# A change to a kernel

A Trainium2 kernel in raw Bass. Each change is traced through the code before it is run; then its result is given, and at the end why.

## The inputs

From the reference program:

~~~python
kernel_name = 'mk_gnn_preln_d2_gnn_r8_f19c20'
~~~

The reference program's inputs, by name, type and shape:

~~~text
x: float32 [6250, 128]
src: int32 [206250]
dst: int32 [206250]
edge_attr_64: float32 [206250, 64]
L0_gnn_W1: float32 [128, 128]
L0_gnn_b1: float32 [128]
L0_gnn_W2: float32 [128, 128]
L0_gnn_b2: float32 [128]
L1_gnn_u: float32 [64, 64]
L1_gnn_w1: float32 [256, 256]
L1_gnn_b1: float32 [256]
L1_gnn_w2: float32 [256, 256]
L1_gnn_b2: float32 [256]
L1_gnn_w3: float32 [256, 128]
L1_gnn_b3: float32 [128]
~~~

## The kernel

This version passes the check below. Parts that the changes do not touch are left out, as marked.

~~~python
from contextlib import ExitStack
import concourse.bass as bass
from concourse import mybir
ALU = mybir.AluOpType
ACT = mybir.ActivationFunctionType
AX = mybir.AxisListType
F32 = mybir.dt.float32
F16 = mybir.dt.float16
I32 = mybir.dt.int32
I16 = mybir.dt.int16
P = 128
N, F = 6250, 128
E = 206250
HI = -(-N // P)
NP = HI * P
TAIL = N - (HI - 1) * P
WN = 8
NW = NP // WN
WC = 3
WSLOTS = WC * P
MV = WN * HI
GW = 8
GN = GW * WN
NG = NW // GW
BG = 7
NB = NG // BG
BN = BG * GN
HG = HI // BG
AC = 19
ASLOTS = AC * P
EF = 64
EPR, EPC = 125, 1650
PADC = 1622
EP = E + P * PADC
SB = 7
SR = 512
NSR = -(-E // SR)
BIG = 8192.0
SC1 = 4096.0
TOP = 16384.0
EPS = 1e-5
ROUNDS = -(-E // WSLOTS) + 1
def build(nc, x, src, dst, attr, W1, b1, W2, b2, u, w1, c1, w2, c2, w3, c3, out):
    with ExitStack() as top:
        def sb(name, shape, dt, ctx=top):
            return ctx.enter_context(nc.sbuf_tensor(name, shape, dt))
        def ps(name, shape, ctx):
            return ctx.enter_context(nc.psum_tensor(name, shape, F32))
        def sem(name, ctx=top):
            return ctx.enter_context(nc.semaphore(name))
        def scratch(name, shape, dt):
            return nc.dram_tensor(name, shape, dt, kind="Internal").ap()
        ql_d = scratch("ql_d", (EP, 2), F32)
        dst_d = scratch("dst_d", (EP,), I16)
        first_d = scratch("first_d", (NP + P,), F32)
        win_d = scratch("win_d", (NW + WN,), F32)
        dis_d = scratch("dis_d", (NP,), F32)
        hT_d = scratch("hT_d", (F, NP), F32)
        h1T_d = scratch("h1T_d", (F, NP), F32)
        adj_d = scratch("adj_d", (P, HI, NP), F16)
        agg_d = scratch("agg_d", (EF, NP), F32)
        ident = sb("ident", [P, P], F32)
        ones = sb("ones", [1, P], F32)
        dis = sb("dis", [P, HI], F32)
        winf = sb("winf", [P, NW + WN], F32)
        win_i = sb("win_i", [1, NW], I32)
        rounds_i = sb("rounds_i", [1, 2], I32)
        iota_mv = sb("iota_mv", [P, MV], F16)
        iota_lo = sb("iota_lo", [P, P, WC], F16)
        wcode = sb("wcode", [P, NW], F32)
        g_hi = sb("g_hi", [P, HI, F], F16)
        g_lo = sb("g_lo", [P, HI, F], F16)
        inv = sb("inv", [P, 1], F32)
        class Chain:
            def __init__(self, eng, s):
                self.eng, self.s, self.n = eng, s, 0
            def step(self, ins):
                self.n += 1
                ins.then_inc(self.s, 1)
            def wait(self):
                self.eng.wait_ge(self.s, self.n)
            def link(self, ins):
                self.step(ins)
                self.wait()
            def reuse(self, k, depth):
                if k >= depth:
                    self.eng.wait_ge(self.s, self.n - depth + 1)
        s_gate = sem("s_gate")
        def gate(eng, s, value):
            eng.wait_ge(s, value)
            eng.sem_inc(s_gate, 1)
        def inverse_root(ch, y, root, d, t):
            ch.link(nc.vector.reciprocal(y, root))
            ch.link(nc.vector.tensor_tensor(t, y, y, ALU.mult))
            ch.link(nc.vector.tensor_tensor(t, t, d, ALU.mult))
            ch.link(nc.vector.tensor_scalar(t, t, -0.5, 1.5, ALU.mult, ALU.add))
            ch.link(nc.vector.tensor_tensor(y, y, t, ALU.mult))
        TB = 4
        BATCH = [(k, min(TB, HI - k)) for k in range(0, HI, TB)]
        def load_nodes(sp, tile, s):
            sp.dma_start(tile[:, 0:HI - 1, :], x[0:(HI - 1) * P, :].rearrange("(c p) f -> p c f", p=P)).then_inc(s, 16)
            sp.dma_start(tile[0:TAIL, HI - 1, :], x[(HI - 1) * P:N, :]).then_inc(s, 16)
        def layer_norm_relu(ch, act_root, v, t, m, r, w, y):
            def wide(a):
                return a[:, :].unsqueeze(2).to_broadcast([P, HI, F])
            ch.link(nc.vector.tensor_reduce(m[:, :], v[:, :, :], AX.X, ALU.add))
            ch.link(nc.vector.tensor_scalar(m[:, :], m[:, :], 1.0 / F, None, ALU.mult))
            ch.link(nc.vector.tensor_tensor(v[:, :, :], v[:, :, :], wide(m), ALU.subtract))
            ch.link(nc.vector.tensor_tensor(t[:, :, :], v[:, :, :], v[:, :, :], ALU.mult))
            ch.link(nc.vector.tensor_reduce(m[:, :], t[:, :, :], AX.X, ALU.add))
            ch.link(nc.vector.tensor_scalar(m[:, :], m[:, :], 1.0 / F, EPS, ALU.mult, ALU.add))
            act_root()
            inverse_root(ch, y[:, :], r[:, :], m[:, :], w[:, :])
            ch.link(nc.vector.tensor_tensor(v[:, :, :], v[:, :, :], wide(y), ALU.mult))
            ch.link(nc.vector.tensor_scalar(v[:, :, :], v[:, :, :], 0.0, None, ALU.max))
        operand_ctx = top.enter_context(ExitStack())
        h = sb("h", [P, HI, F], F32, operand_ctx)
        t = sb("h_t", [P, HI, F], F32, operand_ctx)
        with ExitStack() as ph:
            src_i = sb("src_i", [EPR, EPC], I32, ph)
            dst_i = sb("dst_i", [EPR, EPC], I32, ph)
            hi_i = sb("hi_i", [EPR, EPC], I32, ph)
            ql = sb("ql", [EPR, EPC, 2], F32, ph)
            dst16 = sb("dst16", [EPR, EPC], I16, ph)
            qlpad = sb("qlpad", [P, PADC], F32, ph)
            dstpad = sb("dstpad", [P, PADC], I16, ph)
            rel = sb("rel", [P, P], F32, ph)
            tgt = sb("tgt", [P, HI], F32, ph)
            heads_i = sb("heads_i", [1, NSR], I16, ph)
            heads = sb("heads", [1, NSR], F32, ph)
            heads_b = sb("heads_b", [P, NSR], F32, ph)
            rows = sb("rows", [P, HI, SR], I16, ph)
            cmp = sb("cmp", [P, 4, SR], F16, ph)
            cnt = sb("cnt", [P, HI], F32, ph)
            cnt2 = sb("cnt2", [P, HI], F32, ph)
            row_i = sb("row_i", [P, HI], I32, ph)
            firstT = sb("firstT", [HI, P], F32, ph)
            nextT = sb("nextT", [HI, P], F32, ph)
            disT = sb("disT", [HI, P], F32, ph)
            rootT = sb("rootT", [HI, P], F32, ph)
            tmpT = sb("tmpT", [HI, P], F32, ph)
            winT = sb("winT", [HI, P // WN], F32, ph)
            endc = sb("endc", [1, P], F32, ph)
            cap = sb("cap", [1, 2, ROUNDS], F32, ph)
            len_w = sb("len_w", [1, NW], F32, ph)
            len_g = sb("len_g", [1, NG], F32, ph)
            mx = sb("mx", [1, 2], F32, ph)
            rnd = sb("rnd", [1, 2], F32, ph)
            m, r, w, y = (sb(f"ln1_{n}", [P, HI], F32, ph) for n in "mrwy")
            heads_p = ps("heads_p", [P, 512], ph)
            firstT_p = ps("firstT_p", [HI, P], ph)
            dis_p = ps("dis_p", [P, HI], ph)
            s_edges = sem("s_edges", ph)
            s_iota = sem("s_iota", ph)
            s_codes = sem("s_codes", ph)
            s_pads = sem("s_pads", ph)
            s_stored = sem("s_stored", ph)
            s_heads = sem("s_heads", ph)
            s_heads_p = sem("s_heads_p", ph)
            s_rows_i = sem("s_rows_i", ph)
            s_rows = [sem(f"s_rows{b}", ph) for b in range(HI // SB)]
            s_first = sem("s_first", ph)
            s_firstT_p = sem("s_firstT_p", ph)
            s_firstT = sem("s_firstT", ph)
            s_first_d = sem("s_first_d", ph)
            s_next = sem("s_next", ph)
            s_root = sem("s_root", ph)
            s_var = sem("s_var", ph)
            s_disT = sem("s_disT", ph)
            s_dis_p = sem("s_dis_p", ph)
            s_dve = sem("s_dve", ph)
            s_pad = sem("s_pad1", ph)
            s_x = sem("s_x1", ph)
            s_lnvar = sem("s_lnvar", ph)
            s_lnroot = sem("s_lnroot", ph)
            s_heads_f = sem("s_heads_f", ph)
            block = ph.enter_context(nc.Block())
            @block.sync
            def _(sp):
                sp.dma_start(dst_i[:, :], dst.rearrange("(p c) -> p c", p=EPR)).then_inc(s_edges, 16)
                sp.dma_start(src_i[:, :], src.rearrange("(p c) -> p c", p=EPR)).then_inc(s_edges, 16)
                sp.wait_ge(s_pad, 1)
                load_nodes(sp, h, s_x)
                sp.wait_ge(s_codes, 1)
                sp.dma_start(dst_d[0:E].rearrange("(p c) -> p c", p=EPR), dst16[:, :]).then_inc(s_stored, 16)
                sp.wait_ge(s_pads, 2)
                sp.dma_start(dst_d[E:EP].rearrange("(p c) -> p c", p=P), dstpad[:, :]).then_inc(s_stored, 16)
                sp.wait_ge(s_stored, 32)
                with nc.allow_non_contiguous_dma(reason="one element of each row, once"):
                    sp.dma_start(heads_i[:, :], dst_d[0:NSR * SR].rearrange("(a r c) -> a r c", a=1, c=SR)[:, :, 0]
                                 ).then_inc(s_heads, 16)
                sp.wait_ge(s_codes, 2)
                sp.dma_start(ql_d[0:E, :].rearrange("(p c) t -> p (c t)", p=EPR),
                             ql[:, :, :].rearrange("p c t -> p (c t)")).then_inc(s_stored, 16)
                for half in range(2):
                    sp.dma_start(ql_d[E:EP, :].rearrange("(q p c) t -> q p (c t)", q=2, p=P)[half],
                                 qlpad[:, :]).then_inc(s_stored, 16)
                sp.wait_ge(s_firstT, 1)
                sp.dma_start(first_d[0:NP].rearrange("(p c) -> p c", p=HI), firstT[:, :]).then_inc(s_first_d, 16)
                sp.dma_start(first_d[NP:NP + P].rearrange("(a c) -> a c", a=1), endc[:, :]).then_inc(s_first_d, 16)
                sp.dma_start(win_d[0:NW].rearrange("(p c) -> p c", p=HI), winT[:, :]).then_inc(s_first_d, 16)
                sp.dma_start(win_d[NW:NW + WN].rearrange("(a c) -> a c", a=1), endc[:, 0:WN]).then_inc(s_first_d, 16)
                sp.wait_ge(s_first_d, 64)
                sp.dma_start(nextT[:, :], first_d[1:NP + 1].rearrange("(p c) -> p c", p=HI)).then_inc(s_next, 16)
                sp.dma_start(winf[:, :], win_d.rearrange("(a c) -> a c", a=1).to_broadcast([P, NW + WN])
                             ).then_inc(s_next, 16)
                sp.wait_ge(s_disT, 1)
                sp.dma_start(dis_d.rearrange("(p c) -> p c", p=HI), rootT[:, :]).then_inc(s_stored, 16)
                sp.wait_ge(s_stored, 96)
            @block.gpsimd
            def _(pool):
                nc.gpsimd.iota(rel[:, :], [[1, P]], base=0, channel_multiplier=-1,
                               allow_small_or_imprecise_dtypes=True).then_inc(s_iota, 1)
                nc.gpsimd.iota(tgt[:, :], [[P, HI]], base=0, channel_multiplier=1,
                               allow_small_or_imprecise_dtypes=True).then_inc(s_iota, 1)
                nc.gpsimd.iota(iota_mv[:, :], [[1, MV]], base=0, channel_multiplier=0,
                               allow_small_or_imprecise_dtypes=True).then_inc(s_iota, 1)
                nc.gpsimd.iota(iota_lo[:, :, :], [[1, P], [0, WC]], base=0, channel_multiplier=0,
                               allow_small_or_imprecise_dtypes=True).then_inc(s_iota, 1)
                nc.gpsimd.memset(ones[:, :], 1.0).then_inc(s_iota, 1)
                nc.gpsimd.memset(dstpad[:, :], int(BIG)).then_inc(s_pads, 1)
                nc.gpsimd.memset(qlpad[:, :], -1.0).then_inc(s_pads, 1)
                nc.gpsimd.iota(cap[:, 0, :], [[WSLOTS, ROUNDS]], base=0, channel_multiplier=0,
                               allow_small_or_imprecise_dtypes=True).then_inc(s_iota, 1)
                nc.gpsimd.iota(cap[:, 1, :], [[ASLOTS, ROUNDS]], base=0, channel_multiplier=0,
                               allow_small_or_imprecise_dtypes=True).then_inc(s_iota, 1)
                nc.gpsimd.iota(wcode[:, :], [[MV, NW]], base=0, channel_multiplier=0,
                               allow_small_or_imprecise_dtypes=True).then_inc(s_iota, 1)
                nc.gpsimd.memset(endc[:, :], float(E)).then_inc(s_iota, 1)
# ... lines 230 to 265 left out
                def act_root():
                    ch.link(nc.vector.tensor_copy(w[:, :], m[:, :]))
                    dve.sem_inc(s_lnvar, 1)
                    rows_below()
                    dve.wait_ge(s_lnroot, 1)
# ... lines 271 to 274 left out
                        dve.wait_ge(s_rows[k // SB], 16 * SB)
                    ch.reuse(k, 4)
                    ch.step(nc.vector.tensor_scalar(cmp[:, k % 4, :], rows[:, k, :], tgt[:, k:k + 1], None,
                                                    ALU.is_lt, ALU.add, accum_out=cnt2[:, k:k + 1]))
                ch.wait()
                nc.vector.scalar_tensor_tensor(out=cnt[:, :], in0=cnt[:, :], scalar=float(SR), in1=cnt2[:, :],
                                               op0=ALU.mult, op1=ALU.add).then_inc(s_first, 1)
                dve.wait_ge(s_firstT_p, 1)
                ch.link(nc.vector.tensor_copy(firstT[:, :], firstT_p[:, :]))
                nc.vector.tensor_copy(winT[:, :], firstT[:, 0:P:WN]).then_inc(s_firstT, 1)
                dve.wait_ge(s_next, 32)
                ch.link(nc.vector.tensor_tensor(nextT[:, :], nextT[:, :], firstT[:, :], ALU.subtract))
                nc.vector.tensor_scalar(nextT[:, :], nextT[:, :], 1.0, 1.0, ALU.add, ALU.max).then_inc(s_var, 1)
                nc.vector.tensor_copy(win_i[:, :], winf[0:1, 0:NW])
                ch.step(nc.vector.tensor_tensor(len_w[:, :], winf[0:1, 1:NW + 1], winf[0:1, 0:NW], ALU.subtract))
                ch.link(nc.vector.tensor_tensor(len_g[:, :], winf[0:1, GW:NW + GW:GW], winf[0:1, 0:NW:GW],
                                                ALU.subtract))
                ch.step(nc.vector.tensor_reduce(mx[:, 0:1], len_w[:, :], AX.X, ALU.max))
                ch.link(nc.vector.tensor_reduce(mx[:, 1:2], len_g[:, :], AX.X, ALU.max))
                for k in range(2):
                    ch.link(nc.vector.tensor_scalar(cap[:, k, :], cap[:, k, :], mx[:, k:k + 1], None, ALU.is_lt,
                                                    ALU.add, accum_out=rnd[:, k:k + 1]))
                ch.link(nc.vector.tensor_copy(rounds_i[:, :], rnd[:, :]))
                dve.wait_ge(s_root, 1)
                inverse_root(ch, disT[:, :], rootT[:, :], nextT[:, :], tmpT[:, :])
                nc.vector.tensor_copy(rootT[:, :], disT[:, :]).then_inc(s_disT, 1)
                dve.wait_ge(s_dis_p, 1)
                ch.link(nc.vector.tensor_copy(dis[:, :], dis_p[:, :]))
            @block.scalar
            def _(act):
                act.wait_ge(s_lnvar, 1)
                nc.scalar.activation(r[:, :], m[:, :], ACT.Sqrt).then_inc(s_lnroot, 1)
                act.wait_ge(s_var, 1)
                nc.scalar.activation(rootT[:, :], nextT[:, :], ACT.Sqrt).then_inc(s_root, 1)
            @block.tensor
            def _(pe):
                pe.wait_ge(s_iota, 9)
                pe.wait_ge(s_heads_f, 1)
                nc.tensor.matmul(heads_p[:, 0:NSR], ones[:, :], heads[:, :], start=True, stop=True
                                 ).then_inc(s_heads_p, 1)
                pe.wait_ge(s_first, 1)
                nc.tensor.transpose(firstT_p[:, :], cnt[:, :], ident[:, :]).then_inc(s_firstT_p, 1)
                pe.wait_ge(s_disT, 1)
                nc.tensor.transpose(dis_p[:, :], rootT[:, :], ident[0:HI, 0:HI]).then_inc(s_dis_p, 1)
        with ExitStack() as ph:
            AU = 7
            rows = sb("arows", [P, AU, AC, EF], F32, ph)
            adst = sb("adst", [P, AU, AC], I16, ph)
            arel = sb("arel", [P, AU, 2, AC], F32, ph)
            hot = sb("ahot", [P, AU, AC, GN], F32, ph)
            agg = sb("agg", [EF, NP], F32, ph)
            pos = sb("pos", [P, AC], F32, ph)
            iota_n = sb("iota_n", [P, GN], F32, ph)
            gbase = sb("gbase", [P, NG], F32, ph)
            want = sb("want", [P, NG], F32, ph)
            over = sb("over", [P, NG], F32, ph)
            at_f = sb("at_f", [1, NG], F32, ph)
            at_i = sb("at_i", [1, NG], I32, ph)
            sdis = sb("sdis1", [P, HI], F32, ph)
            hT = sb("hT", [P, 2, TB * P], F32, ph)
            agg_p = [ps(f"agg_p{k}", [EF, GN], ph) for k in range(AU)]
            tp = ps("tp1", [P, TB * P], ph)
            s_const = sem("s_aconst", ph)
            s_off = sem("s_off", ph)
            s_loaded = [sem(f"s_loaded{k}", ph) for k in range(AU)]
            s_hot = sem("s_hot", ph)
            s_summed = sem("s_summed", ph)
            s_added = sem("s_added", ph)
            s_agg_d = sem("s_agg_d", ph)
            s_round = sem("s_round", ph)
            s_done = sem("s_adone", ph)
            s_dve = sem("s_adve", ph)
            s_sdis = sem("s_sdis1", ph)
            s_t = sem("s_t1", ph)
            s_hi = sem("s_hi1", ph)
            s_turned = sem("s_turned1", ph)
            s_kept = sem("s_kept1", ph)
            s_hT = [sem(f"s_hT{k}", ph) for k in range(2)]
            block = ph.enter_context(nc.Block())
            def attr_rounds(eng):
                return eng.value_load(rounds_i[0:1, 1:2], min_val=1, max_val=ROUNDS)
            @block.gpsimd
            def _(pool):
                nc.gpsimd.iota(pos[:, :], [[1, AC]], base=0, channel_multiplier=AC,
                               allow_small_or_imprecise_dtypes=True).then_inc(s_const, 1)
                nc.gpsimd.iota(iota_n[:, :], [[1, GN]], base=0, channel_multiplier=0,
                               allow_small_or_imprecise_dtypes=True).then_inc(s_const, 1)
                nc.gpsimd.iota(gbase[:, :], [[-GN, NG]], base=0, channel_multiplier=0,
                               allow_small_or_imprecise_dtypes=True).then_inc(s_const, 1)
                nc.gpsimd.memset(agg[:, :], 0.0).then_inc(s_const, 1)
                nc.gpsimd.tensor_scalar(sdis[:, :], dis[:, :], SC1, 0.0, ALU.mult, ALU.add).then_inc(s_sdis, 1)
                pool.wait_ge(s_sdis, 1)
                nc.gpsimd.tensor_tensor(t[:, :, :], h[:, :, :], sdis[:, :].unsqueeze(2).to_broadcast([P, HI, F]),
                                        ALU.mult).then_inc(s_t, 1)
                pool.wait_ge(s_hi, 1)
                nc.gpsimd.tensor_tensor(g_lo[:, :, :], t[:, :, :], g_hi[:, :, :], ALU.subtract)
            @block.scalar
            def _(act):
                for i, (k, n) in enumerate(BATCH):
                    act.wait_ge(s_turned, i + 1)
                    if i >= 2:
                        act.wait_ge(s_hT[i % 2], 16 * (i // 2))
                    nc.scalar.copy(hT[:, i % 2, 0:n * P], tp[:, 0:n * P]).then_inc(s_kept, 1)
                    act.wait_ge(s_kept, i + 1)
                    act.dma_start(hT_d[:, k * P:(k + n) * P], hT[:, i % 2, 0:n * P]).then_inc(s_hT[i % 2], 16)
                act.wait_ge(s_t, 1)
                nc.scalar.copy(g_hi[:, :, :], t[:, :, :]).then_inc(s_hi, 1)
                for q in range(2):
                    act.wait_ge(s_hT[q], 16 * len(BATCH[q::2]))
            @block.sync
            def _(sp):
                rounds = attr_rounds(sp)
                with sp.Fori(0, rounds) as r:
                    gate(sp, s_off, r + 1)
                    with sp.Fori(0, NG // AU) as i:
                        for k in range(AU):
                            at = sp.value_load(at_i[0:1, bass.ds(AU * i + k, 1)], min_val=0, max_val=E - ASLOTS)
                            sp.wait_ge(s_summed, (r * (NG // AU) + i) * AU + (k + 1))
                            sp.dma_start(rows[:, k, :, :].rearrange("p c f -> p (c f)"),
                                         attr[bass.ds(at, ASLOTS), :].rearrange("(p c) f -> p (c f)", p=P)
                                         ).then_inc(s_loaded[k], 16)
                            sp.dma_start(adst[:, k, :],
                                         dst_d[bass.ds(at, ASLOTS)].rearrange("(p c) -> p c", p=P)
                                         ).then_inc(s_loaded[k], 16)
                sp.wait_ge(s_done, rounds)
                sp.dma_start(agg_d, agg[:, :]).then_inc(s_agg_d, 16)
                sp.wait_ge(s_agg_d, 16)
            @block.tensor
            def _(pe):
                rounds = attr_rounds(pe)
                pe.sem_inc(s_summed, AU)
                for i, (k, n) in enumerate(BATCH):
                    if i >= 1:
                        pe.wait_ge(s_kept, i)
                    for c in range(n):
                        ins = nc.tensor.transpose(tp[:, c * P:(c + 1) * P], h[:, k + c, :], ident[:, :])
                    ins.then_inc(s_turned, 1)
                with pe.Fori(0, rounds) as r:
                    with pe.Fori(0, NG // AU) as i:
                        for k in range(AU):
                            pe.wait_ge(s_loaded[k], (r * (NG // AU) + i + 1) * 32)
                            pe.wait_ge(s_hot, (r * (NG // AU) + i) * AU + (k + 1))
                            pe.wait_ge(s_added, (r * (NG // AU) + i) * AU + (k + 1))
                            for c in range(AC):
                                ins = nc.tensor.matmul(agg_p[k][:, :], rows[:, k, c, :], hot[:, k, c, :],
                                                       start=(c == 0), stop=(c == AC - 1))
                            ins.then_inc(s_summed, 1)
            @block.vector
            def _(dve):
                ch = Chain(dve, s_dve)
                dve.sem_inc(s_added, AU)
                dve.wait_ge(s_const, 4)
                ch.link(nc.vector.tensor_copy(want[:, :], winf[:, 0:NW:GW]))
                rounds = attr_rounds(dve)
                def add_group(n, g, k):
                    dve.wait_ge(s_summed, n + (AU + 1))
                    nc.vector.tensor_tensor(agg[:, bass.ds(g * GN, GN)], agg[:, bass.ds(g * GN, GN)],
                                            agg_p[k][:, :], ALU.add).then_inc(s_added, 1)
                def hot_group(r, i, k):
                    n = (r * (NG // AU) + i) * AU + k
                    g = AU * i + k
                    dve.wait_ge(s_loaded[k], (r * (NG // AU) + i + 1) * 32)
                    dve.wait_ge(s_summed, n + 1)
                    nc.vector.tensor_scalar(arel[:, k, 0, :], pos[:, :], over[:, bass.ds(g, 1)], BIG,
                                            ALU.is_lt, ALU.mult).then_inc(s_dve, 1)
                    dve.wait_ge(s_dve, 2 * n + 2)
                    nc.vector.scalar_tensor_tensor(out=arel[:, k, 1, :], in0=adst[:, k, :],
                                                   scalar=gbase[:, bass.ds(g, 1)], in1=arel[:, k, 0, :],
                                                   op0=ALU.add, op1=ALU.add).then_inc(s_dve, 1)
                    dve.wait_ge(s_dve, 2 * n + 3)
                    nc.vector.tensor_tensor(hot[:, k, :, :], iota_n[:, :].unsqueeze(1).to_broadcast([P, AC, GN]),
                                            arel[:, k, 1, :].unsqueeze(2).to_broadcast([P, AC, GN]),
                                            ALU.is_equal).then_inc(s_hot, 1)
                LAG = 3
                with dve.Fori(0, rounds) as r:
                    nc.vector.tensor_scalar(at_f[:, :], want[0:1, :], float(E - ASLOTS), None, ALU.min
                                            ).then_inc(s_round, 1)
                    dve.wait_ge(s_round, r * 2 + 1)
                    nc.vector.tensor_copy(at_i[:, :], at_f[:, :]).then_inc(s_off, 1)
                    nc.vector.tensor_scalar(over[:, :], want[:, :], -float(E - ASLOTS), 0.0, ALU.add, ALU.max
                                            ).then_inc(s_round, 1)
                    gate(dve, s_round, r * 2 + 2)
                    n0 = r * NG
                    for k in range(AU):
                        hot_group(r, 0, k)
                        if k >= LAG:
                            add_group(n0 + (k - LAG), k - LAG, k - LAG)
                    with dve.Fori(1, NG // AU) as i:
                        for k in range(AU):
                            hot_group(r, i, k)
                            add_group(n0 + i * AU + (k - LAG), i * AU + (k - LAG), (k - LAG) % AU)
                    for k in range(AU - LAG, AU):
                        add_group(n0 + (NG - AU + k), NG - AU + k, k)
                    gate(dve, s_added, (r + 1) * NG + AU)
                    nc.vector.tensor_scalar(want[:, :], want[:, :], float(ASLOTS), None, ALU.add
                                            ).then_inc(s_done, 1)
                    gate(dve, s_done, r + 1)
        operand_ctx.close()
        def aggregate(layer, total):
            with ExitStack() as ph:
                RING = 4
                CW = 512
                NC = NP // CW
                slots = sb(f"slots{layer}", [P, RING, GW, WC, 2], F32, ph)
                code = sb(f"code{layer}", [P, RING, GW, WC], F32, ph)
                lo = sb(f"lo{layer}", [P, RING, GW, WC], F16, ph)
                mv = sb(f"mv{layer}", [P, GW, WC, MV], F16, ph)
                st = sb(f"st{layer}", [P, GW, P, WC], F16, ph)
                adj_all = sb(f"adj{layer}", [P, 2 * HI * CW], F16, ph)
                adj = adj_all[:, 0:2 * HI * BN].rearrange("p (b h n) -> p b h n", b=2, h=HI)
                adj_in = adj_all[:, :].rearrange("p (b h n) -> p b h n", b=2, h=HI)
                zeros = sb(f"zeros{layer}", [P, P], F16, ph)
                win_p = ps(f"win_p{layer}", [P, 4, 512], ph)
                dense_p = ps(f"dense_p{layer}", [P, 2, 512], ph)
                s_slots = [sem(f"s_slots{layer}_{h}", ph) for h in range(2)]
                slots_ready = sem(f"slots_ready{layer}", ph)
                codes_ready = sem(f"codes_ready{layer}", ph)
                hot_ready = sem(f"hot_ready{layer}", ph)
                built = sem(f"built{layer}", ph)
                evicted = sem(f"evicted{layer}", ph)
                saved = sem(f"saved{layer}", ph)
                dense_done = sem(f"dense_done{layer}", ph)
                taken = sem(f"taken{layer}", ph)
                zeroed = sem(f"zeroed{layer}", ph)
                in_ready = [sem(f"in_ready{layer}_{h}", ph) for h in range(2)]
                in_done = sem(f"in_done{layer}", ph)
                in_taken = sem(f"in_taken{layer}", ph)
                block = ph.enter_context(nc.Block())
                def load_rounds(eng):
                    return eng.value_load(rounds_i[0:1, 0:1], min_val=1, max_val=ROUNDS)
                def either(eng, rounds, build, load):
                    if layer == 1:
                        build(eng, rounds)
                    else:
                        with eng.If(rounds > 1):
                            build(eng, rounds)
                        with eng.Else():
                            load(eng)
                @block.sync
                def _(sp):
                    def build(sp, rounds):
                        sp.sem_inc(s_slots[1], 16)
                        with sp.Fori(0, rounds) as r:
                            with sp.Fori(0, NG // 2) as i:
                                for h in range(2):
                                    g = 2 * i + h
                                    _, at = nc.values_load_multi_w_load_instructions(
                                        win_i[0:1, bass.ds(g * GW, GW)], engines=(sp.engine,), min_val=0, max_val=E)
                                    sp.wait_ge(codes_ready, (r * NG + g) * 2 + 2)
                                    for k in range(GW):
                                        sp.dma_start(
                                            slots[:, bass.ds(g % RING, 1), k, :, :].rearrange("p a c t -> p (a c t)"),
                                            ql_d[bass.ds(at[k] + r * WSLOTS, WSLOTS), :]
                                            .rearrange("(p c) t -> p (c t)", p=P)).then_inc(s_slots[h], 16)
                                    gate(sp, s_slots[1 - h],
                                         (r * (NG // 2) + i) * (16 * GW) + (16 if h == 0 else 16 * GW))
                                    sp.sem_inc(slots_ready, 1)
                        gate(sp, s_slots[1], rounds * (NG // 2 * 16 * GW) + 16)
                        sp.sem_inc(slots_ready, 1)
                    def load(sp):
                        with sp.Fori(0, NC // 2) as c2:
                            for h in range(2):
                                sp.wait_ge(in_done, c2 * 2 + (h + 1))
                                sp.dma_start(adj_in[:, h, :, :], adj_d[:, :, bass.ds((c2 * 2 + h) * CW, CW)]
                                             ).then_inc(in_ready[h], 16)
                        sp.wait_ge(in_done, NC + 1)
                        sp.dma_start(adj_in[:, 0, :, 0:NP - NC * CW], adj_d[:, :, NC * CW:NP]
                                     ).then_inc(in_ready[0], 16)
                    either(sp, load_rounds(sp), build, load)
                @block.gpsimd
                def _(pool):
                    nc.gpsimd.memset(zeros[:, :], 0.0).then_inc(zeroed, 1)
                    def build(pool, rounds):
                        pool.sem_inc(codes_ready, 2 * RING)
                        with pool.Fori(0, rounds) as r:
                            with pool.Fori(0, NG) as g:
                                gate(pool, slots_ready, r * NG + g + 2)
                                gate(pool, hot_ready, (r * NG + g) * GW + GW)
                                nc.gpsimd.tensor_tensor(
                                    code[:, bass.ds(g % RING, 1), :, :].rearrange("p a w c -> p (a w) c"),
                                    slots[:, bass.ds(g % RING, 1), :, :, 0].rearrange("p a w c -> p (a w) c"),
                                    wcode[:, bass.ds(g * GW, GW)].unsqueeze(2).to_broadcast([P, GW, WC]),
                                    ALU.subtract).then_inc(codes_ready, 1)
                                nc.gpsimd.tensor_copy(
                                    lo[:, bass.ds(g % RING, 1), :, :].rearrange("p a w c -> p (a w) c"),
                                    slots[:, bass.ds(g % RING, 1), :, :, 1].rearrange("p a w c -> p (a w) c")
                                ).then_inc(codes_ready, 1)
                    either(pool, load_rounds(pool), build, lambda pool: pool.sem_inc(s_gate, 1))
                @block.vector
                def _(dve):
                    nc.vector.memset(total[:, :], 0.0).then_inc(zeroed, 1)
                    gate(dve, zeroed, 2)
                    def group(r, g):
                        n = r * NW + g * GW
                        gate(dve, codes_ready, (r * NG + g) * 2 + (2 * RING + 2))
                        for k in range(GW):
                            dve.wait_ge(built, n + (k + 1))
                            nc.vector.tensor_tensor(
                                st[:, k, :, :], iota_lo[:, :, :],
                                lo[:, bass.ds(g % RING, 1), k, :].to_broadcast([P, P, WC]), ALU.is_equal)
                            for c in range(WC):
                                ins = nc.vector.tensor_scalar(mv[:, k, c, :], iota_mv[:, :],
                                                              code[:, bass.ds(g % RING, 1), k, c], None, ALU.is_equal)
                            ins.then_inc(hot_ready, 1)
                    def add_block(r, b):
                        dve.wait_ge(dense_done, r * NB + b + 2)
                        nc.vector.tensor_tensor(
                            total[:, bass.ds(b * BN, BN)], total[:, bass.ds(b * BN, BN)],
                            dense_p[:, bass.ds(b % 2, 1), 0:BN].rearrange("p b n -> p (b n)"), ALU.add
                        ).then_inc(taken, 1)
                    def build(dve, rounds):
                        dve.sem_inc(taken, 2)
                        dve.sem_inc(hot_ready, RING * GW)
                        with dve.Fori(0, rounds) as r:
                            with dve.Fori(0, 2 * BG) as g:
                                group(r, g)
                            with dve.Fori(2, NB) as b:
                                group(r, b * BG)
                                add_block(r, b - 2)
                                with dve.Fori(1, BG) as j:
                                    group(r, b * BG + j)
                            add_block(r, NB - 2)
                            add_block(r, NB - 1)
                    either(dve, load_rounds(dve), build, lambda dve: dve.sem_inc(s_gate, 1))
                @block.scalar
                def _(act):
                    def build(act, rounds):
                        act.sem_inc(evicted, 4)
                        act.sem_inc(saved, 16)
                        with act.Fori(0, rounds) as r:
                            with act.Fori(0, NB) as b:
                                with act.Fori(0, BG) as j:
                                    for k in range(GW):
                                        gate(act, built, r * NW + b * (BG * GW) + j * GW + (GW + k + 1))
                                        nc.scalar.copy(
                                            adj[:, bass.ds(b % 2, 1), :, bass.ds(j * GN + k * WN, WN)]
                                            .rearrange("p b h d -> p d (b h)"),
                                            win_p[:, k % 4, 0:MV].rearrange("p (d h) -> p d h", d=WN)
                                        ).then_inc(evicted, 1)
                                if layer == 1:
                                    gate(act, saved, (r * NB + b) * 16 + 16)
                                    gate(act, evicted, r * NW + b * (BG * GW) + (BG * GW + 4))
                                    act.dma_start(adj_d[:, :, bass.ds(b * BN, BN)],
                                                  adj[:, bass.ds(b % 2, 1), :, :].rearrange("p b h n -> p (b h) n")
                                                  ).then_inc(saved, 16)
                        if layer == 1:
                            gate(act, saved, rounds * (NB * 16) + 16)
                    def load(act):
                        act.sem_inc(in_taken, 2)
                        with act.Fori(0, NC // 2) as c2:
                            for h in range(2):
                                gate(act, in_done, c2 * 2 + (h + 3))
                                nc.scalar.copy(total[:, bass.ds((c2 * 2 + h) * CW, CW)], dense_p[:, h, :]
                                               ).then_inc(in_taken, 1)
                        act.wait_ge(in_done, NC + 3)
                        nc.scalar.copy(total[:, NC * CW:NP], dense_p[:, 0, 0:NP - NC * CW])
                    either(act, load_rounds(act), build, load)
                @block.tensor
                def _(pe):
                    def build_window(r, i, k):
                        n = r * NW + i * GW + (k + 1)
                        pe.wait_ge(hot_ready, n + RING * GW)
                        pe.wait_ge(evicted, n)
                        for c in range(WC):
                            ins = nc.tensor.matmul(win_p[:, k % 4, 0:MV], st[:, k, :, c], mv[:, k, c, :],
                                                   start=(c == 0), stop=(c == WC - 1))
                        ins.then_inc(built, 1)
                    def bank(b):
                        return dense_p[:, bass.ds(b % 2, 1), 0:BN].rearrange("p b n -> p (b n)")
                    filler = g_hi[:, 0:BN // P + 1, :].rearrange("p h f -> p (h f)")[:, 0:BN]
                    def open_block(r, b):
                        gate(pe, evicted, r * NW + b * (BG * GW) + (BG * GW + 4))
                        gate(pe, taken, r * NB + b + 1)
                        nc.tensor.matmul(bank(b), zeros[:, :], filler, start=True, stop=False)
                    def multiply(b, j, k):
                        part = adj[:, bass.ds(b % 2, 1), bass.ds(j * HG + k, 1), :].rearrange("p b h n -> p (b h n)")
                        for g in (g_hi, g_lo):
                            nc.tensor.matmul(bank(b), g[:, bass.ds(j * HG + k, 1), :].rearrange("p h f -> p (h f)"),
                                             part, start=False, stop=False)
                    def close_block(b):
                        nc.tensor.matmul(bank(b), zeros[:, :], filler, start=False, stop=True
                                         ).then_inc(dense_done, 1)
                    def build(pe, rounds):
                        pe.sem_inc(built, GW)
                        pe.sem_inc(dense_done, 1)
                        gate(pe, zeroed, 2)
                        with pe.Fori(0, rounds) as r:
                            with pe.Fori(0, BG) as j:
                                for k in range(GW):
                                    build_window(r, j, k)
                            with pe.Fori(1, NB) as b:
                                open_block(r, b - 1)
                                with pe.Fori(0, BG) as j:
                                    for k in range(GW):
                                        build_window(r, b * BG + j, k)
                                        if k < HG:
                                            multiply(b - 1, j, k)
                                close_block(b - 1)
                            open_block(r, NB - 1)
                            with pe.Fori(0, BG) as j:
                                for k in range(HG):
                                    multiply(NB - 1, j, k)
# ... lines 677 to 680 left out
                        def block_product(h, n):
                            for c in range(HI):
                                for g in (g_hi, g_lo):
                                    ins = nc.tensor.matmul(dense_p[:, h, 0:n], g[:, c, :], adj_in[:, h, c, 0:n],
                                                           start=(c == 0 and g is g_hi),
                                                           stop=(c == HI - 1 and g is g_lo))
                            ins.then_inc(in_done, 1)
# ... lines 688 to 746 left out
                def _(pool):
                    if layer == 1:
                        pool.wait_ge(s_max, 1)
                        nc.gpsimd.partition_all_reduce(m1[:, :], m1[:, :], P, bass.bass_isa.ReduceOp.max
                                                       ).then_inc(s_all, 1)
# ... lines 752 to 797 left out
                def _(act):
                    act.wait_ge(s_w, 32)
                    for c in range(NB):
                        act.wait_ge(s_lin, c + 1)
                        nc.scalar.activation(hn[:, c * BN:(c + 1) * BN], lin_p[:, c % 2, 0:BN], ACT.Relu,
                                             bias=b_sb[:, 0:1]).then_inc(s_hn, 1)
                    if layer == 1:
                        for i, (k, n) in enumerate(BATCH):
                            act.wait_ge(s_node, i + 1)
                            nc.scalar.copy(g_hi[:, k:k + n, :], node[:, k:k + n, :]).then_inc(s_hi, 1)
# ... lines 808 to 824 left out
        def mlp():
            M1, M2 = w1.shape[1] // P, w2.shape[1] // P
            KU = F + EF
            SLOPE = 0.01
            CH = [(k, min(TB, HI - k)) for k in range(0, HI, TB)]
# ... lines 830 to 903 left out
                    def act_root():
                        ch.link(nc.vector.tensor_copy(w[:, :], m[:, :]))
                        dve.sem_inc(s_var, 1)
                        dve.wait_ge(s_root, 1)
# ... lines 908 to 912 left out
                    def leaky(i, n, z, a, s_in, s_done):
                        dve.wait_ge(s_in, i + 1)
                        nc.vector.scalar_tensor_tensor(out=a[:, i % 2, :, 0:n * P], in0=z[:, i % 2, :, 0:n * P],
                                                       scalar=SLOPE, in1=z[:, i % 2, :, 0:n * P],
                                                       op0=ALU.mult, op1=ALU.max).then_inc(s_done, 1)
# ... lines 918 to 999 left out
_INS = ['x', 'src', 'dst', 'edge_attr_64', 'L0_gnn_W1', 'L0_gnn_b1', 'L0_gnn_W2', 'L0_gnn_b2', 'L1_gnn_u',
        'L1_gnn_w1', 'L1_gnn_b1', 'L1_gnn_w2', 'L1_gnn_b2', 'L1_gnn_w3', 'L1_gnn_b3']
def kernel(**inputs):
# ... lines 1003 to 1008 left out
    for name in _INS:
        a = _np.ascontiguousarray(inputs[name])
        arrays[f"in_{name}_dram"] = a
        args.append(nc.dram_tensor(f"in_{name}_dram", a.shape, _mybir.dt.from_np(a.dtype), kind="ExternalInput").ap())
    out = nc.dram_tensor("out_0_dram", (6250, 128), _mybir.dt.float32, kind="ExternalOutput").ap()
# ... lines 1014 to 1017 left out
~~~

## The check

Each version is built for the chip and then run in the instruction-level simulator with its race detector on. The run must end, and the outputs must be finite and agree with the reference within bounds. A version can fail by a data race, a semaphore race, a deadlock, NaN or inf, wrong values, a read of memory that it has not written, or a refusal by the build. The simulator fills memory that was never written with NaN and refuses most reads of bytes that still belong to an earlier tile. The race detector takes semaphore waits and drains, with what follows from them, as order. Queue order serves between TensorE's matmuls and transposes, except in the row-tile case below; on another engine it does not order a compute instruction's write after an earlier compute instruction's read, whatever the distance. It also counts as data races, when nothing orders them, two engines on one PSUM bank and 32-partition quadrant, reads included; two matmuls from different row tiles of one tiling mode into one bank and quadrant; and two Pool instructions in which different Q7 cores both read or both write the same 16 partitions, the cores being counted from each operand's start partition. A wait on an engine's compute instruction covers its earlier compute instructions. Most reads of SBUF or PSUM bytes last written under another tensor's name are refused, padding included.

## Change 1, to the kernel above

~~~diff
--- before.py
+++ after.py
@@ -16,7 +16,7 @@
 TAIL = N - (HI - 1) * P
 WN = 8
 NW = NP // WN
-WC = 3
+WC = 2
 WSLOTS = WC * P
 MV = WN * HI
 GW = 8
@@ -26,7 +26,7 @@
 NB = NG // BG
 BN = BG * GN
 HG = HI // BG
-AC = 19
+AC = 17
 ASLOTS = AC * P
 EF = 64
 EPR, EPC = 125, 1650
@@ -472,7 +472,7 @@
         operand_ctx.close()
         def aggregate(layer, total):
             with ExitStack() as ph:
-                RING = 4
+                RING = BG
                 CW = 512
                 NC = NP // CW
                 slots = sb(f"slots{layer}", [P, RING, GW, WC, 2], F32, ph)
~~~

### Trace

1. Diff, in order. `WC = 3` to `2`: WSLOTS 384 to 256, ROUNDS 539 to 807; touches `iota_lo`, `cap`, `slots`, `code`, `lo`, `mv`, `st`, the window matmul chain. `AC = 19` to `17`: ASLOTS 2432 to 2176; touches `rows`, `adst`, `arel`, `hot`, `pos`, `over`, `at_i`. `RING = 4` to `BG` = 7: touches the slots of `slots`, `code`, `lo` and the initial counts of `codes_ready` (8 to 14) and `hot_ready` (32 to 56).

2. Round counts. E/NW = 206250/784 is about 263 edges per window, above 256, so some window must exceed 256 and the window count is at least 2. A 64-node group averages about 2105 against 2176; attr may need one or two rounds. `ALU.is_lt, ALU.add, accum_out=rnd` counts r with r*SLOTS < max, the ceiling. The multi-round paths therefore matter.

3. Space, phase one. `cap` grows from 4312 to 6456 bytes, `iota_lo` falls from 768 to 512. Top-level tensors sum to 37056 bytes, `h` and `h_t` to 50176, the phase tensors to 119550 (`rows` 50176, edge arrays 36300, pads 9732, the remainder 23342). Total 206782, against about 208 KiB after the DMA scratch; about 6 KiB remains, and 32-byte rounding of some fifty tensors costs less. In `aggregate`, `mv` and `st` shrink by 8320 bytes while the rings grow by 224. It fits.

4. Is `ql_d` overrun? `at[k] + r * WSLOTS` at most 206250 + 806*256 + 256 = 412842; EP = 206250 + 207616 = 413866. In range. `pos` uses `channel_multiplier=AC`, matching `(p c)` order. `at_i` is capped at E - ASLOTS = 204074, and `over` masks re-read edges.

5. Attr, round 0 to 1. Could `want`, `over` or `at_i` be overwritten early? `gate(dve, s_added, (r + 1) * NG + AU)` holds until every add, which follows every matmul and load, hence every `value_load`. `gate(dve, s_done, r + 1)` orders `want`; the `s_round` gate r*2+2 covers the copy that read `at_f`. `s_dve` begins at 1 and rises by 2 per group, matching 2n+2 and 2n+3 with n continuing at 98. Groups reject foreign edges by `is_equal`, so each edge counts once. Closed.

6. Slot ring, load side. `sp.wait_ge(codes_ready, (r * NG + g) * 2 + 2)` from 14: g=6 asks 14 and passes; g=7 asks 16, both group 0 Pool reads. A middle g=50 asks 102 = 14 + 2*44, group 43, the same slot (1). At r=1, g=0: global 98 asks 198, global group 91; 98 % 7 = 0 and 91 % 7 = 0, slot 0. Because 98 is a multiple of 7, the restart of g keeps the slot sequence. The former ring 4 would lose that alignment (98 % 4 = 2), but one round never needed it.

7. Does an odd ring break the two `s_slots` semaphores? They follow h, not slot. Loads of g=2i on semaphore 0 are awaited at 128(i+1) before 2i+2 issues; semaphore 1, begun at 16, is awaited at 128i+16. The Trainium skill warns about two in-flight DMAs sharing one semaphore's count; here a group's eight loads are awaited in full before that semaphore's next group. `slots_ready` g+2 then means group g landed. Closed.

8. Code ring. Pool asks `hot_ready` 8g+8 from 56: g=7 asks 64, group 0 consumed. Vector asks `codes_ready` 2g+16, both writes of g. PE asks n+56, the nth operand. No cycle among the loads: loads of g need group g-7, and of the loads after its own that needs only the issue of g-6.

9. Round two downstream. `adj` slot 0 is rewritten only after `built` for a new window, issued after the previous round's multiplies; NB=14 keeps parity. In layer 1 `gate(act, saved, ...)` orders saves. For `total`, PE's `taken` gate followed by `dense_done` orders the later add after the earlier. Lines after the last multiplies are partly left out.

10. Layer 2 now takes `with eng.If(rounds > 1)` on every engine, rebuilding rather than loading the incomplete `adj_d`. All five load the same `rounds_i`. The If writes all 448 columns of an `adj` slot before multiplying. Fine.

11. WC=2 matmul chain: start at c=0, stop at c=1; `lo` broadcast shapes follow WC. Whether register `g % 7` lowers differently from `% 4` is not stated by the Trainium skill; no printed line forbids it.

12. Forecast: the riskiest access is the slot load at the round boundary, closed by the `codes_ready` wait with NG divisible by 7. No fault found; a pass is expected.

Verdict before the run: it passes the check (chance of passing: 84 in 100).

### Result

The version passed the check.

## Why change 1 passed

A near version failed with a data race:

~~~text
RaceCondition: Single-core race (core 0)
WRITE(slots1) without proper synchronization with prior op READ(slots1) which is Pool instruction #267, but this WRITE is only synchronized with Pool instructions through #264. The current op is SDMA packets on HWDGE queue of SP (qSPDynamicHW) engines 0,1,2,3,4,5,6,7,8,9,10,11,12,13,14,15 (#1194 on engine 0).
Prior Instruction I-2076 :  PL TensorTensor out=[dt.float32@code1_set:R[Pool_tmp_2095][[64, 128], [1, 16]]] in=[dt.float32@slots1_set:R[Pool_tmp_2083][[128, 128], [2, 16]], dt.float32@wcode_set:R[Pool_tmp_2089][[784, 128], [1, 8], [0, 2]]] op=AluOpType.subtract  update:S[codes_ready1]++1
[cut]
~~~

From that version to this one:

~~~diff
--- before.py
+++ after.py
@@ -473,5 +473,5 @@
         def aggregate(layer, total):
             with ExitStack() as ph:
-                RING = 4
+                RING = BG
                 CW = 512
                 NC = NP // CW
~~~

The weak place is the round boundary in `aggregate`. With `WC = 2`, 206250 edges over 784 windows average about 263, above 256 slots, so at least two rounds run. `g` restarts at 0 each round, while `sp.wait_ge(codes_ready, (r * NG + g) * 2 + 2)` counts globally and slots follow `g % RING`.

With `RING = BG`, global group 98 asks 198 = 14 + 2·92: groups 0 to 91 are read. Group 91 is the last user of slot 0, because 98 is a multiple of 7.

In the near version `RING` is 4, so 198 = 8 + 2·95 covers groups 0 to 94 only. Round 1's first load goes into slot 0, last read by group 96 (96 % 4 = 0). The message names an SP DMA write to `slots1` against a Pool subtract, #267, ordered only through #264. Two Pool compute instructions per group put group 96's subtract third after group 94's copy, which fits that gap; the group numbers are inferred.

The rule comes from the code: the wait covers groups only up to the one `RING` earlier, and a slot is protected only if its last user is among them, so `NG` must be a multiple of `RING` once rounds repeat. With `WC = 3` and a single round the restart never happens; the first kernel's pass implies one round there, since a second round would leave the same gap at `RING = 4`.

On a chip. No chip run of this version is shown, and a pass in the simulator leaves that open.

The trace in hindsight. Step 6 decided it: it recounted the `codes_ready` wait across the restart and noted that ring 4 gives 98 % 4 = 2, which accounts for the near version's message. Its remark that "one round never needed it" does not follow from the average of 263 against 384 slots, which does not bound the largest window, but the original kernel's pass with `RING = 4` supports it. Step 9 rests partly on left-out lines, as it says. The pass settles, for the simulator, step 11's doubt about `g % 7` and step 3's claim that the tensors fit.

To carry over. When a change makes an outer loop run more than once, check that a ring indexed by the inner counter divides the inner trip count if its reuse wait counts globally.
